# A small Pool instruction placed ahead of the accumulating row scatter in the MoE stage, with its own scratch tile

A Trainium2 kernel in raw Bass, reviewed for correctness before it was run.

## The reference

~~~python
import numpy as np
import jax
import jax.numpy as jnp
def _softmax(x, axis=-1):
    return jax.nn.softmax(x, axis=axis)
def _gelu(x):
    return jax.nn.gelu(x, approximate=True)
def _silu(x):
    return jax.nn.silu(x)
def _sigmoid(x):
    return jax.nn.sigmoid(x)
def _layernorm(x, axis=-1, eps=1e-05):
    m = jnp.mean(x, axis=axis, keepdims=True)
    v = jnp.var(x, axis=axis, keepdims=True)
    return (x - m) / jnp.sqrt(v + eps)
def _scatter_add(tgt, idx, src, axis=0):
    return tgt.at[idx].add(src)
def _segment_sum(src, seg, n):
    return jax.ops.segment_sum(src, seg, n)
kernel_name = 'mk_macaron_d1_jaxref_r8_01b902'
def setup_inputs(seed: int=0):
    np.random.seed(seed)
    _w = jnp.asarray
    def _L0_attn_setup():
        import jax, jax.numpy as jnp
        import numpy as np
        EPS = 1e-12
        def _ln(x, g, b):
            m = x.mean(-1, keepdims=True)
            v = x.var(-1, keepdims=True)
            return (x - m) / jnp.sqrt(v + EPS) * g + b
        def _shift(x):
            return jnp.pad(x[:, :-1], ((0, 0), (1, 0), (0, 0)))
        key = jax.random.key(seed)
        ks = jax.random.split(key, 20)
        B, T, H = (4, 256, 256)
        I = 4 * H
        f32 = jnp.float32
        def gamma(k):
            return 1.0 + 0.1 * jax.random.normal(k, (H,), f32)
        def beta(k):
            return 0.1 * jax.random.normal(k, (H,), f32)
        def w(k, i, o):
            return 0.02 * jax.random.normal(k, (i, o), f32)
        return {'x': jax.random.normal(ks[0], (B, T, H), f32), 'ln1_g': gamma(ks[1]), 'ln1_b': beta(ks[2]), 'ln2_g': gamma(ks[3]), 'ln2_b': beta(ks[4]), 'tm_g': gamma(ks[5]), 'tm_b': beta(ks[6]), 'time_decay': -(0.2 + jax.random.uniform(ks[7], (H,), f32)), 'time_first': jax.random.uniform(ks[8], (H,), f32), 'Wk': w(ks[9], H, H), 'Wv': w(ks[10], H, H), 'Wr': w(ks[11], H, H), 'Wo': w(ks[12], H, H), 'bo': jnp.zeros((H,), f32), 'cm_g': gamma(ks[13]), 'cm_b': beta(ks[14]), 'Wck': w(ks[15], H, I), 'Wcv': w(ks[16], I, H), 'Wcr': w(ks[17], H, H)}
    _L0_attn_in = _L0_attn_setup()
    def _L0_ffn_setup():
        import jax, jax.numpy as jnp
        import numpy as np
        B, S, D = (2, 256, 256)
        H, KV, HD = (16, 4, 128)
        E, F, TOPK = (8, 512, 2)
        THETA = 1000000.0
        EPS = 1e-05
        def rmsnorm(x, w):
            var = jnp.mean(jnp.square(x), axis=-1, keepdims=True)
            return x * jax.lax.rsqrt(var + EPS) * w
        def rope_cos_sin(seq_len):
            inv_freq = 1.0 / THETA ** (jnp.arange(0, HD, 2, dtype=jnp.float32) / HD)
            ang = jnp.arange(seq_len, dtype=jnp.float32)[:, None] * inv_freq[None, :]
            return (jnp.cos(ang)[None, :, None, :], jnp.sin(ang)[None, :, None, :])
        def apply_rope(x, cos, sin):
            x1, x2 = jnp.split(x, 2, axis=-1)
            return jnp.concatenate([x1 * cos - x2 * sin, x2 * cos + x1 * sin], axis=-1)
        def attention(x, wq, wk, wv, wo):
            b, s, _ = x.shape
            q = (x @ wq).reshape(b, s, H, HD)
            k = (x @ wk).reshape(b, s, KV, HD)
            v = (x @ wv).reshape(b, s, KV, HD)
            cos, sin = rope_cos_sin(s)
            q = apply_rope(q, cos, sin)
            k = apply_rope(k, cos, sin)
            rep = H // KV
            k = jnp.repeat(k, rep, axis=2)
            v = jnp.repeat(v, rep, axis=2)
            scores = jnp.einsum('bqhd,bkhd->bhqk', q, k) / np.sqrt(HD)
            causal = jnp.tril(jnp.ones((s, s), dtype=bool))
            scores = jnp.where(causal[None, None], scores, jnp.finfo(scores.dtype).min)
            probs = jax.nn.softmax(scores, axis=-1)
            out = jnp.einsum('bhqk,bkhd->bqhd', probs, v).reshape(b, s, H * HD)
            return out @ wo
        def moe(x, gate_w, w1, w3, w2):
            b, s, d = x.shape
            xt = x.reshape(b * s, d)
            logits = xt @ gate_w
            topv, topi = jax.lax.top_k(logits, TOPK)
            probs = jax.nn.softmax(topv, axis=-1)
            w = jnp.zeros_like(logits)
            for kk in range(TOPK):
                w = w + jax.nn.one_hot(topi[:, kk], E, dtype=logits.dtype) * probs[:, kk:kk + 1]
            out = jnp.zeros_like(xt)
            for e in range(E):
                h = jax.nn.silu(xt @ w1[e]) * (xt @ w3[e])
                out = out + w[:, e:e + 1] * (h @ w2[e])
            return out.reshape(b, s, d)
        key = jax.random.key(seed)
        ks = jax.random.split(key, 10)
        init = lambda k, shape: jax.random.normal(k, shape, jnp.float32) * 0.02
        return {'hidden_states': jax.random.normal(ks[0], (B, S, D), jnp.float32), 'norm1_w': jnp.ones((D,), jnp.float32), 'norm2_w': jnp.ones((D,), jnp.float32), 'wq': init(ks[1], (D, H * HD)), 'wk': init(ks[2], (D, KV * HD)), 'wv': init(ks[3], (D, KV * HD)), 'wo': init(ks[4], (H * HD, D)), 'gate_w': init(ks[5], (D, E)), 'w1': init(ks[6], (E, D, F)), 'w3': init(ks[7], (E, D, F)), 'w2': init(ks[8], (E, F, D))}
    _L0_ffn_in = _L0_ffn_setup()
    _d = {'L0_attn_x': _L0_attn_in['x'], 'L0_attn_ln1_g': _L0_attn_in['ln1_g'], 'L0_attn_ln1_b': _L0_attn_in['ln1_b'], 'L0_attn_ln2_g': _L0_attn_in['ln2_g'], 'L0_attn_ln2_b': _L0_attn_in['ln2_b'], 'L0_attn_tm_g': _L0_attn_in['tm_g'], 'L0_attn_tm_b': _L0_attn_in['tm_b'], 'L0_attn_time_decay': _L0_attn_in['time_decay'], 'L0_attn_time_first': _L0_attn_in['time_first'], 'L0_attn_Wk': _L0_attn_in['Wk'], 'L0_attn_Wv': _L0_attn_in['Wv'], 'L0_attn_Wr': _L0_attn_in['Wr'], 'L0_attn_Wo': _L0_attn_in['Wo'], 'L0_attn_bo': _L0_attn_in['bo'], 'L0_attn_cm_g': _L0_attn_in['cm_g'], 'L0_attn_cm_b': _L0_attn_in['cm_b'], 'L0_attn_Wck': _L0_attn_in['Wck'], 'L0_attn_Wcv': _L0_attn_in['Wcv'], 'L0_attn_Wcr': _L0_attn_in['Wcr'], 'L0_ffn_norm1_w': _L0_ffn_in['norm1_w'], 'L0_ffn_norm2_w': _L0_ffn_in['norm2_w'], 'L0_ffn_wq': _L0_ffn_in['wq'], 'L0_ffn_wk': _L0_ffn_in['wk'], 'L0_ffn_wv': _L0_ffn_in['wv'], 'L0_ffn_wo': _L0_ffn_in['wo'], 'L0_ffn_gate_w': _L0_ffn_in['gate_w'], 'L0_ffn_w1': _L0_ffn_in['w1'], 'L0_ffn_w3': _L0_ffn_in['w3'], 'L0_ffn_w2': _L0_ffn_in['w2']}
    _x0 = _d['L0_attn_x']
    _d['L0_attn_x'] = jax.random.normal(jax.random.fold_in(jax.random.key(seed), 1), (1, 1024, 256), dtype=_x0.dtype)
    del _x0
    return _d
def reference(L0_attn_x, L0_attn_ln1_g, L0_attn_ln1_b, L0_attn_ln2_g, L0_attn_ln2_b, L0_attn_tm_g, L0_attn_tm_b, L0_attn_time_decay, L0_attn_time_first, L0_attn_Wk, L0_attn_Wv, L0_attn_Wr, L0_attn_Wo, L0_attn_bo, L0_attn_cm_g, L0_attn_cm_b, L0_attn_Wck, L0_attn_Wcv, L0_attn_Wcr, L0_ffn_norm1_w, L0_ffn_norm2_w, L0_ffn_wq, L0_ffn_wk, L0_ffn_wv, L0_ffn_wo, L0_ffn_gate_w, L0_ffn_w1, L0_ffn_w3, L0_ffn_w2):
    def _L0_attn_ref(x, ln1_g, ln1_b, ln2_g, ln2_b, tm_g, tm_b, time_decay, time_first, Wk, Wv, Wr, Wo, bo, cm_g, cm_b, Wck, Wcv, Wcr):
        import jax, jax.numpy as jnp
        import numpy as np
        EPS = 1e-12
        def _ln(x, g, b):
            m = x.mean(-1, keepdims=True)
            v = x.var(-1, keepdims=True)
            return (x - m) / jnp.sqrt(v + EPS) * g + b
        def _shift(x):
            return jnp.pad(x[:, :-1], ((0, 0), (1, 0), (0, 0)))
        B, T, H = x.shape
        x1 = _ln(x, ln1_g, ln1_b)
        xln = _ln(x1, tm_g, tm_b)
        xs = _shift(xln)
        mix = xln * time_first + xs * (1.0 - time_first)
        v = xln @ Wv
        r = jax.nn.sigmoid(mix @ Wr)
        dec = jnp.exp(time_decay[None, :] * (T - 1 - jnp.arange(T))[:, None])
        vmix = jnp.einsum('bth,th->bh', v, dec)[:, None, :]
        time_out = r * (vmix @ Wo + bo)
        x2 = x + time_out
        xc = _ln(_ln(x2, ln2_g, ln2_b), cm_g, cm_b)
        xcs = _shift(xc)
        kc = jnp.square(jax.nn.relu(xcs @ Wck))
        vc = kc @ Wcv
        rc = jax.nn.sigmoid(xc @ Wcr)
        return x2 + rc * vc
    def _L0_ffn_ref(hidden_states, norm1_w, norm2_w, wq, wk, wv, wo, gate_w, w1, w3, w2):
        import jax, jax.numpy as jnp
        import numpy as np
        B, S, D = (2, 256, 256)
        H, KV, HD = (16, 4, 128)
        E, F, TOPK = (8, 512, 2)
        THETA = 1000000.0
        EPS = 1e-05
        def rmsnorm(x, w):
            var = jnp.mean(jnp.square(x), axis=-1, keepdims=True)
            return x * jax.lax.rsqrt(var + EPS) * w
        def rope_cos_sin(seq_len):
            inv_freq = 1.0 / THETA ** (jnp.arange(0, HD, 2, dtype=jnp.float32) / HD)
            ang = jnp.arange(seq_len, dtype=jnp.float32)[:, None] * inv_freq[None, :]
            return (jnp.cos(ang)[None, :, None, :], jnp.sin(ang)[None, :, None, :])
        def apply_rope(x, cos, sin):
            x1, x2 = jnp.split(x, 2, axis=-1)
            return jnp.concatenate([x1 * cos - x2 * sin, x2 * cos + x1 * sin], axis=-1)
        def attention(x, wq, wk, wv, wo):
            b, s, _ = x.shape
            q = (x @ wq).reshape(b, s, H, HD)
            k = (x @ wk).reshape(b, s, KV, HD)
            v = (x @ wv).reshape(b, s, KV, HD)
            cos, sin = rope_cos_sin(s)
            q = apply_rope(q, cos, sin)
            k = apply_rope(k, cos, sin)
            rep = H // KV
            k = jnp.repeat(k, rep, axis=2)
            v = jnp.repeat(v, rep, axis=2)
            scores = jnp.einsum('bqhd,bkhd->bhqk', q, k) / np.sqrt(HD)
            causal = jnp.tril(jnp.ones((s, s), dtype=bool))
            scores = jnp.where(causal[None, None], scores, jnp.finfo(scores.dtype).min)
            probs = jax.nn.softmax(scores, axis=-1)
            out = jnp.einsum('bhqk,bkhd->bqhd', probs, v).reshape(b, s, H * HD)
            return out @ wo
        def moe(x, gate_w, w1, w3, w2):
            b, s, d = x.shape
            xt = x.reshape(b * s, d)
            logits = xt @ gate_w
            topv, topi = jax.lax.top_k(logits, TOPK)
            probs = jax.nn.softmax(topv, axis=-1)
            w = jnp.zeros_like(logits)
            for kk in range(TOPK):
                w = w + jax.nn.one_hot(topi[:, kk], E, dtype=logits.dtype) * probs[:, kk:kk + 1]
            out = jnp.zeros_like(xt)
            for e in range(E):
                h = jax.nn.silu(xt @ w1[e]) * (xt @ w3[e])
                out = out + w[:, e:e + 1] * (h @ w2[e])
            return out.reshape(b, s, d)
        attn_out = attention(rmsnorm(hidden_states, norm1_w), wq, wk, wv, wo)
        h = hidden_states + attn_out
        out = h + moe(rmsnorm(h, norm2_w), gate_w, w1, w3, w2)
        return out
    x = L0_attn_x
    x = x + 0.5 * _L0_ffn_ref(_layernorm(x, axis=-1), L0_ffn_norm1_w, L0_ffn_norm2_w, L0_ffn_wq, L0_ffn_wk, L0_ffn_wv, L0_ffn_wo, L0_ffn_gate_w, L0_ffn_w1, L0_ffn_w3, L0_ffn_w2)
    x = x + _L0_attn_ref(_layernorm(x, axis=-1), L0_attn_ln1_g, L0_attn_ln1_b, L0_attn_ln2_g, L0_attn_ln2_b, L0_attn_tm_g, L0_attn_tm_b, L0_attn_time_decay, L0_attn_time_first, L0_attn_Wk, L0_attn_Wv, L0_attn_Wr, L0_attn_Wo, L0_attn_bo, L0_attn_cm_g, L0_attn_cm_b, L0_attn_Wck, L0_attn_Wcv, L0_attn_Wcr)
    x = x + 0.5 * _L0_ffn_ref(_layernorm(x, axis=-1), L0_ffn_norm1_w, L0_ffn_norm2_w, L0_ffn_wq, L0_ffn_wk, L0_ffn_wv, L0_ffn_wo, L0_ffn_gate_w, L0_ffn_w1, L0_ffn_w3, L0_ffn_w2)
    return x
_drawn_inputs = setup_inputs
def setup_inputs(seed=0):
    import zlib
    import numpy as np
    out = dict(_drawn_inputs(seed))
    spreads = {'L0_attn_bo': (0.0, 0.408), 'L0_ffn_norm1_w': (1.0, 0.6), 'L0_ffn_norm2_w': (1.0, 0.6)}
    factors = {'L0_attn_ln1_g': 8.0,
     'L0_attn_ln1_b': 8.0,
     'L0_attn_ln2_g': 8.0,
     'L0_attn_ln2_b': 8.0,
     'L0_attn_tm_g': 8.0,
     'L0_attn_tm_b': 8.0,
     'L0_attn_time_decay': 7.235,
     'L0_attn_time_first': 8.0,
     'L0_attn_Wr': 8.0,
     'L0_attn_cm_g': 8.0,
     'L0_attn_cm_b': 8.0,
     'L0_attn_Wck': 3.724,
     'L0_attn_Wcv': 3.359,
     'L0_attn_Wcr': 8.0,
     'L0_ffn_wq': 8.0,
     'L0_ffn_wk': 8.0,
     'L0_ffn_wv': 4.41,
     'L0_ffn_wo': 4.472,
     'L0_ffn_gate_w': 6.514,
     'L0_ffn_w1': 5.836,
     'L0_ffn_w3': 5.73,
     'L0_ffn_w2': 5.739}
    for name, (base, spread) in spreads.items():
        noise = np.random.default_rng([zlib.crc32(name.encode()), seed]).standard_normal(out[name].shape)
        drawn = base * np.exp(spread * noise) if base else spread * noise
        out[name] = jnp.asarray(drawn.astype(out[name].dtype))
    for name, factor in factors.items():
        out[name] = (out[name] * factor).astype(out[name].dtype)
    return out
~~~

## The kernel before

This version passed the check below.

Parts that the change does not touch are left out, as marked.

~~~python
from contextlib import ExitStack
import numpy as np
import concourse.bass as bass
from concourse import mybir
F32 = mybir.dt.float32
F32R = mybir.dt.float32r
BF16 = mybir.dt.bfloat16
I32 = mybir.dt.int32
U32 = mybir.dt.uint32
ALU = mybir.AluOpType
ACT = mybir.ActivationFunctionType
AX = mybir.AxisListType
P = 128
T, D = 1024, 256
NT, DC = T // P, D // P
HEADS, KVH, HD = 16, 4, 128
REP = HEADS // KVH
E, F = 8, 512
FC = F // P
TOPK = 2
NS = (TOPK * T + E * (P - 1)) // P
RI = 1024
IC = RI // P
HALF = 512
SCALE = float(1.0 / np.sqrt(HD))
EPS, EPS_RWKV = 1e-5, 1e-12
BIG = 1e30
THETA = 1000000.0
RES = 2
TURNS = NT * (NT + 1) // 2
SOFT = NT * REP
# ... lines 32 to 86 left out
        if step[0] == "scores" and step[1] == 4:
            later.append((step, ("rotated", "q1", step[2])))
        if step[:2] == ("scores", NT):
            later += [(step, ("rotated", "q0", hd)) for hd in range(REP)] + [(step, ("rotated", "k", 0))]
    for step, before in later:
        steps[step][3].append(before)
    leaves = {"scores": ["exp"], "project": ["straight"]}
    free_at = dict.fromkeys(("PE", "ACT", "DVE", "Pool"), 0.0)
    done, orders, slots = {}, {e: [] for e in free_at}, []
    while len(done) < len(steps):
        best = None
        for step, (engine, us, at, before) in steps.items():
            if step in done or any(x not in done for x in before):
                continue
            start = max([free_at[engine]] + [done[x] + (0.12 if steps[x][0] != engine else 0.07 * (engine != "PE")) for x in before])
            if step[0] in ("scores", "project") and len(slots) >= 2:
                user = slots[-2]
                left = [("v_low", user[2], 0)] if user[1] == "v" else [(what, *user[1:]) for what in leaves[user[0]]]
                if any(x not in done for x in left):
                    continue
                start = max([start] + [done[x] + 0.12 for x in left])
            rank = (max(start, free_at[engine] + SLACK[engine]), at, start)
            if best is None or rank < best[0]:
                best = (rank, start, step)
        _, start, step = best
        engine, us, _, _ = steps[step]
        done[step] = free_at[engine] = start + us
        orders[engine].append(step)
        if step[0] in ("scores", "project"):
            slots.append(step)
    if more:
        assert slots[-2:] == [("project", "v", 0), ("project", "v", 1)]
    return orders, max(done.values())
EARLY = 2
DUE = {"q1": 0.3, "q1_each": 0.7, "q0": 4.6, "q0_each": 0.5}
SLACK = {"PE": 0.1, "ACT": 0.1, "DVE": 0.1, "Pool": 0.1}
def slot_users(order):
    found, n, last = {}, 0, [None, None]
    for step in order["PE"]:
        if step[0] in ("scores", "project"):
            found[step] = (n % 2, n // 2, last[n % 2])
            last[n % 2] = step
            n += 1
    return found, n // 2
_first = [("k", 0), ("q0", 0), ("q0", 1), ("q0", 2), ("q0", 3), ("k", 1)]
def staggered(*lags):
    return [(what, *_first[n - lag]) for n in range(len(_first) + max(lag for _, lag in lags))
            for what, lag in lags if 0 <= n - lag < len(_first)]
def _softmaxes(what):
    return [(what, i, hd) for i in range(EARLY) for hd in range(REP)]
FIRST = {
    "PE": [("project", *b) for b in _first] + _softmaxes("scores") + [("project", "v", 0), ("project", "v", 1)],
    "ACT": staggered(("crossed", 0), ("qk_high", 2)) + _softmaxes("exp") + [("v_high", 0, 0), ("v_high", 1, 0)],
    "DVE": [step for step in staggered(("straight", 0), ("qk_sum", 1), ("qk_low", 2)) if step[0] != "qk_low" or _first.index(step[1:]) % 2]
           + _softmaxes("max") + [("v_low", 0, 0), ("v_low", 1, 0)],
    "Pool": [step for step in staggered(("times_sines", 0), ("qk_low", 2)) if step[0] != "qk_low" or not _first.index(step[1:]) % 2],
}
C_KEY, C_THR, C_BEFORE, C_SLOT = 0, 8, 72, 136
C_TOKEN = C_SLOT + NS * E
C_ALL = C_TOKEN + NT + 1
ROW = D + 2
def constants():
    inv = (1.0 / THETA ** (np.arange(0, HD, 2, dtype=np.float32) / np.float32(HD))).astype(np.float32)
    ang = np.arange(T, dtype=np.float32)[None, :] * inv[:, None]
    cos, sin = np.cos(ang).astype(np.float32), np.sin(ang).astype(np.float32)
    rope = np.concatenate([np.concatenate([cos, cos]), np.concatenate([-sin, sin])], axis=1)
    ident = np.eye(P, dtype=np.float32)
    r = np.arange(P)
    mask = np.where(r[None, :] <= r[:, None], 0.0, -BIG).astype(np.float32)
    before = (r[:, None] < r[None, :]).astype(np.float32)
    small = np.zeros((P, C_ALL), np.float32)
    e = np.arange(E)
    small[:, C_KEY:C_KEY + E] = E - e
    small[:, C_THR:C_THR + E * E] = np.tile(P * e, E)
    small[:, C_BEFORE:C_BEFORE + E * E] = (e[None, :] < e[:, None]).ravel()
    small[:, C_SLOT:C_TOKEN] = np.repeat(np.arange(NS), E)
    small[:, C_TOKEN:] = r[:, None] + P * np.arange(NT + 1)
    left = np.tile((T - 1 - np.arange(T, dtype=np.float32))[None, :], (P, 1))
    return {
        "c_rope": np.ascontiguousarray(rope, np.float32),
        "c_square": np.ascontiguousarray(np.concatenate([ident, mask, before], axis=1)),
        "c_small": small,
        "c_left": np.ascontiguousarray(left, np.float32),
    }
def macaron(nc, a, out, scratch):
    xs_dram, sum_dram, xsave_dram = scratch
    with ExitStack() as ctx:
        def sb(name, shape, dt=F32, c=ctx):
            return c.enter_context(nc.sbuf_tensor(name, shape, dt))
        def sem(name):
            return ctx.enter_context(nc.semaphore(name))
        ps = ctx.enter_context(nc.psum_tensor("ps", [P, 8, 512], F32))
        h = sb("h", [P, NT, D])
        rope = sb("rope", [P, 2, T])
        with ExitStack() as phase:
            sb("x_place", [P, NT, D], c=phase)
            xs = sb("xs", [P, 2, ROW], c=phase)
            ys = sb("ys", [P, 2, D], c=phase)
            xsT = sb("xsT", [P, 2, 2, DC, P], F32R, c=phase)
            hid = sb("hid", [P, 2, F], c=phase)
            hidT = sb("hidT", [P, 2, 2, F], F32R, c=phase)
        with ExitStack() as phase:
            sb("x_place_too", [P, NT, D], c=phase)
            kT_low0 = sb("kT_low0", [P, IC // 2, HALF], F32R, c=phase)
            kT_high = sb("kT_high", [P, IC, HALF], F32R, c=phase)
        probs = sb("probs", [P, 2, REP, T])
        flat = probs[:].rearrange("p a b t -> p (a b t)")
        x = flat[:, 0:NT * D].rearrange("p (t d) -> p t d", t=NT)
        y = flat[:, NT * D:2 * NT * D].rearrange("p (t d) -> p t d", t=NT)
        rows_out = flat[:, NT * D:NT * D + TOPK * NT * ROW].rearrange("p (k t w) -> p k t w", k=TOPK, t=NT)
        gated = flat[:, 0:2 * F].rearrange("p (b n) -> p b n", b=2)
        square = sb("square", [P, 3, P])
        ident = square[:, 0, :]
        square16 = sb("square16", [P, 3, P], BF16)
        ones16 = sb("ones16", [P, P], BF16)
        ones = sb("ones", [P, P])
        small = sb("small", [P, C_ALL])
        cols = sb("cols", [P, 2, 8])
        gate = sb("gate", [P, DC, E])
        blank = sb("blank", [P, ROW])
        slot_token = sb("slot_token", [P, 2], U32)
        slot_weight = sb("slot_weight", [P, 2])
        stats = sb("stats", [P, NT, 6])
        meanvar = sb("meanvar", [P, NT, 2])
        mean = sb("mean", [P, NT])
        var = sb("var", [P, 2, NT])
        std = sb("std", [P, 2, NT])
        rstd = sb("rstd", [P, 2, NT])
        negmax = sb("negmax", [P, 8])
        rowsum = sb("rowsum", [P, 4 * REP])
        rowinv = sb("rowinv", [P, 4 * REP])
        with ExitStack() as phase:
            sb("resident", [P, RES, 3 * DC * F], c=phase)
            tokT = sb("tokT", [P, 2, DC, T], F32R, c=phase)
            keysT = sb("keysT", [P, 2, T], F32R, c=phase)
            values = sb("values", [P, 2, NT, HD], F32R, c=phase)
            queriesT = sb("queriesT", [P, 2, REP, T], F32R, c=phase)
            straight = sb("straight", [P, 2, HALF], c=phase)
            crossed = sb("crossed", [P, 2, HALF], c=phase)
            probsT = sb("probsT", [P, 3, 2, REP * P], F32R, c=phase)
            attnT = sb("attnT", [P, 2, 2, REP * P], F32R, c=phase)
            w_in = sb("w_in", [P, DC, REP * HD + 2 * HD], c=phase)
            w_qkv = sb("w_qkv", [P, 2, DC, REP * HD + 2 * HD], F32R, c=phase)
            wo_in = sb("wo_in", [P, REP, D], c=phase)
            w_o = sb("w_o", [P, 2, REP, D], F32R, c=phase)
        with ExitStack() as phase:
            experts = sb("experts", [P, E, 3 * DC * F], c=phase)
            w1 = experts[:, :, 0:DC * F].rearrange("p e (c n) -> p e c n", c=DC)
            w3 = experts[:, :, DC * F:2 * DC * F].rearrange("p e (c n) -> p e c n", c=DC)
            w2 = experts[:, :, 2 * DC * F:].rearrange("p e (c n) -> p e c n", c=FC)
            logits = sb("logits", [P, NT, E], c=phase)
            work = sb("work", [P, NT, E], c=phase)
            pick = sb("pick", [P, 2, NT, E], c=phase)
            both = sb("both", [P, NT, E], BF16, c=phase)
            top = sb("top", [P, 2, NT], c=phase)
            key = sb("key", [P, NT], c=phase)
            wts = sb("wts", [P, 2, NT], c=phase)
            count = sb("count", [P, E], c=phase)
            cube = sb("cube", [P, NS, E], c=phase)
            tiles = sb("tiles", [P, E], c=phase)
            first = sb("first", [P, E], c=phase)
            slotf = sb("slotf", [P, 2, NT], c=phase)
            slot = sb("slot", [P, 2, NT], U32, c=phase)
            ownerf = sb("ownerf", [P, NS], c=phase)
            owner = sb("owner", [P, NS], I32, c=phase)
            with ExitStack() as tiles_phase:
                parts13 = sb("parts13", [P, 2, 2, 2 * DC * F], F32R, c=tiles_phase)
                parts2 = sb("parts2", [P, 2, 2, FC * D], F32R, c=tiles_phase)
            xT = sb("xT", [P, DC, 1 + T], c=phase)
            kT_low1 = sb("kT_low1", [P, IC // 2, HALF], F32R, c=phase)
            Wv = sb("Wv", [P, DC, D], c=phase)
            Wr = sb("Wr", [P, DC, D], c=phase)
            Wo = sb("Wo", [P, DC, D], c=phase)
            Wck = sb("Wck", [P, DC, RI], c=phase)
            Wcv = sb("Wcv", [P, IC, D], c=phase)
            Wcr = sb("Wcr", [P, DC, D], c=phase)
            rows = sb("rows", [P, 5, D], c=phase)
        with ExitStack() as phase:
            sb("resident_too", [P, RES, 3 * DC * F], c=phase)
            mixT = sb("mixT", [P, DC, T], c=phase)
            decay = sb("decay", [P, HALF], c=phase)
            vsum = sb("vsum", [P, 4], c=phase)
            vmix = sb("vmix", [P, 2], c=phase)
            vwide = sb("vwide", [P, DC, P], c=phase)
            u = sb("u", [P, D], c=phase)
            rg = sb("rg", [P, 2, HALF], c=phase)
            ck_parts = sb("ck_parts", [P, 2, DC, RI], F32R, c=phase)
            cv_parts = sb("cv_parts", [P, 2, IC, D], F32R, c=phase)
            cr_parts = sb("cr_parts", [P, 2, DC, D], F32R, c=phase)
            xT_parts = sb("xT_parts", [P, 2, DC, 1 + T], F32R, c=phase)
        relu = mixT[:].rearrange("p c (k n) -> p (c k) n", k=2)
        crossed4 = flat[:, 0:NT * D].rearrange("p (k n) -> p k n", k=4)
        straight4 = flat[:, NT * D:2 * NT * D].rearrange("p (k n) -> p k n", k=4)
        left = y
        leftv = flat[:, NT * D:NT * D + T]
        N1, N2, TMG, TMB, CMG, CMB, TF, TD = range(8)
        S = {}
        for name in (
            "square_in consts_in experts_in x_in cols_in blank_set blank_out pad_out qkv_in wo_in rwkv_in left_in saved x_back stored "
            "h_ready owner_ready dve_step consts_ready var_ready std_ready y_ready turned xT_ready "
            "w_split wo_split projected_qk projected_v cross_ready straight_ready rotated qk_ready v_high v_low "
            "sines_in qk_sum qk_high "
            "tokT_high tokT_low scores_ready max_ready exp_done rowinv_ready pool_step "
            "turn_done probsT_high probsT_low pv_done attnT_high attnT_low squared out_ps out_added xT_clear "
            "logits_ps routing_ps routed pick_ready scattered gap_ready gap_exp "
            "rstd_ready rows_copied base_ready base_out meta_ready added sum_in_first sum_in_last "
            "xs_turned xsT_high xsT_ready up_done silu_done hid_ready hid_turned hidT_high hidT_ready down_done ys_ready "
            "w13_high w13_low w2_high w2_low "
            "mix_ready v_done decay_done decay_used vw_ready u_done u_ready r_done r_ready r_used ck_done ck_relu ck_sq "
            "rows_in shift_ready gained scaled biased kT_high kT_ready ck_split ck_split_low xT_high xT_low "
            "cv_done cv_sig cv_used x_final out_ready"
        ).split():
            S[name] = sem(name)
        xs_in = [sem("xs_in_even"), sem("xs_in_odd")]
        PAR = [(NS + 1) // 2, NS // 2]
        x_dram = a["L0_attn_x"].rearrange("a (t p) d -> p (a t) d", p=P)
        out_dram = out.rearrange("a (t p) d -> p (a t) d", p=P)
        xsave = xsave_dram.rearrange("(t p) d -> p t d", p=P)
        xs_tiles = xs_dram.rearrange("(n p) d -> p n d", p=P)
        sums = sum_dram.rearrange("(t p) d -> p t d", p=P)
        wq_d = a["L0_ffn_wq"].rearrange("(c p) (g n) -> p c g n", p=P, g=KVH)
        wk_d = a["L0_ffn_wk"].rearrange("(c p) (g n) -> p c g n", p=P, g=KVH)
        wv_d = a["L0_ffn_wv"].rearrange("(c p) (g n) -> p c g n", p=P, g=KVH)
        wo_d = a["L0_ffn_wo"].rearrange("(g r p) d -> p g r d", p=P, g=KVH)
        def chunks(name):
            return a[name].rearrange("(c p) n -> p c n", p=P)
        def column(name):
            return a[name].rearrange("(c p) -> p c", p=P)
        def softmax_n(gg, i, hd):
            return gg * SOFT + i * REP + hd
        ORDERS = {more: group_order(more)[0] for more in (True, False)}
        TURN_OF = [0, 4]
        class Group:
            def __init__(self, f, g, order):
                self.gg = f * KVH + g
                self.users, _ = slot_users(order)
                self.first = first = order is FIRST
                self.qk0 = 10 * KVH * f + (0 if first else 6 + 10 * g)
                self.qk = {}
                for step in order["PE"]:
                    if step[0] == "project" and step[1] != "v":
# ... lines 328 to 376 left out
                        load_expert(e)
                    blank_slots(0)
                    sp.dma_start(sums[:, NT, :], blank[:, 0:D]).then_inc(S["pad_out"], 16)
                else:
                    sp.wait_ge(S["ck_split_low"], 3)
                    sp.wait_ge(S["r_done"], NT // 2)
                    sp.wait_ge(S["u_done"], 1)
                    load(0)
                    sp.wait_ge(S["x_final"], 1)
                    sp.dma_start(xsave, x).then_inc(S["saved"], 16)
                    blank_slots(1)
                with sp.Fori(1, KVH) as g:
                    sp.wait_ge(S["w_split"], 2 * (f * KVH + g))
                    sp.wait_ge(S["wo_split"], 2 * (f * KVH + g))
                    load(g)
            def load_xs(k, par):
                sp.dma_start(xs[:, par, :], xs_tiles[:, bass.ds(2 * k + par, 1), :]).then_inc(xs_in[par], 16)
            def moe(f):
                sp.wait_ge(S["out_ps"], 2 * NT * KVH * (f + 1))
                sp.wait_ge(S["squared"], NT * (f + 1))
                sp.dma_start(x, x_dram if f == 0 else xsave).then_inc(S["x_back"], 16)
                for e in range(RES, E):
                    load_expert(e)
                sp.wait_ge(S["base_ready"], f + 1)
                sp.dma_start(sums[:, 0:NT, :], h[:]).then_inc(S["base_out"], 16)
                sp.wait_ge(S["scattered"], 16 * 16 * (f + 1))
                for par in range(2):
                    load_xs(0, par)
                with sp.Fori(0, (NS - 3) // 2) as k:
                    for par in range(2):
                        sp.wait_ge(S["meta_ready"], NS * f + 2 * k + par + 1)
                        load_xs(k + 1, par)
                sp.wait_ge(S["meta_ready"], NS * f + NS - 2)
                load_xs((NS - 1) // 2, 0)
                sp.wait_ge(S["added"], 16 * NS * (f + 1))
                if f == 0:
                    sp.dma_start(x[:, 0:NT // 2, :], sums[:, 0:NT // 2, :]).then_inc(S["sum_in_first"], 16)
                    sp.dma_start(x[:, NT // 2:, :], sums[:, NT // 2:NT, :]).then_inc(S["sum_in_last"], 16)
                    for n, name in enumerate(("ln1_g", "ln1_b", "ln2_g", "ln2_b", "bo")):
                        sp.dma_start(rows[:, n, :], a["L0_attn_" + name].rearrange("(a d) -> a d", a=1)
                                     .broadcast_to([P, D])).then_inc(S["rows_in"], 16)
                    for tile, src in ((Wv, "L0_attn_Wv"), (Wr, "L0_attn_Wr"), (Wo, "L0_attn_Wo"),
                                      (Wck, "L0_attn_Wck"), (Wcv, "L0_attn_Wcv"), (Wcr, "L0_attn_Wcr")):
                        sp.dma_start(tile[:], chunks(src)).then_inc(S["rwkv_in"], 16)
            attention_weights(0)
            moe(0)
            sp.wait_ge(S["turned"], 3 * NT)
            sp.dma_start(leftv, a["c_left"]).then_inc(S["left_in"], 16)
            attention_weights(1)
            sp.wait_ge(S["saved"], 16)
            moe(1)
            sp.dma_start(out.rearrange("a t d -> (a t) d"), sum_dram[0:T, :]).then_inc(S["stored"], 16)
            sp.wait_ge(S["stored"], 16)
        @block.gpsimd
        def _(pool):
            pool.wait_ge(S["consts_ready"], 1)
            pool.wait_ge(S["consts_in"], 16 * 3)
            def split(g_n, dst, src, arrived, need, signal):
                pool.wait_ge(S[arrived], need * (g_n + 1))
                one = ones[:, 0:1].rearrange("p (a b) -> p a b", a=1).broadcast_to([P, src.shape[1], src.shape[2]])
                pool.tensor_tensor(dst[:, 0], src, one, ALU.mult).then_inc(S[signal], 1)
                pool.wait_ge(S[signal], 2 * g_n + 1)
                pool.tensor_tensor(dst[:, 1], src, dst[:, 0].bitcast(F32), ALU.subtract).then_inc(S[signal], 1)
            def group(f, g, order):
                grp = Group(f, g, order)
                for what, i, k in order["Pool"]:
                    if what == "wo_split":
                        continue
                    if what == "w_split":
                        pool.wait_ge(S["projected_qk"], grp.qk_n(("q1", REP - 1)) + 1)
                        split(grp.gg + 1, w_qkv, w_in[:], "qkv_in", 48, "w_split")
                        continue
                    _, half, dst = qk_place(i, k)
                    n, (direct, across) = grp.qk_n((i, k)), grp.terms((i, k))
                    if what == "qk_low":
                        pool.wait_ge(S["qk_high"], len(_first) * f + grp.qk[i, k] + 1)
                        if grp.qk[i, k] or f:
                            pool.wait_ge(S["qk_ready"], n)
                        pool.tensor_tensor(dst[:, 1], direct, dst[:, 0].bitcast(F32), ALU.subtract
                                           ).then_inc(S["qk_ready"], 1)
                        continue
                    pool.wait_ge(S["cross_ready"], n + 1)
                    if what == "times_sines":
                        pool.tensor_tensor(across, across, rope[:, 1, half * HALF:(half + 1) * HALF], ALU.mult
                                           ).then_inc(S["sines_in"], 1)
                        continue
                    r = n - len(_first) * (f + 1)
                    pool.tensor_tensor(across, across, rope[:, 1, half * HALF:(half + 1) * HALF], ALU.mult
                                       ).then_inc(S["rotated"], 1)
                    pool.wait_ge(S["rotated"], 3 * r + 1)
                    pool.wait_ge(S["straight_ready"], n + 1)
                    pool.tensor_tensor(dst[:, 0], direct, across, ALU.add).then_inc(S["rotated"], 1)
                    pool.wait_ge(S["rotated"], 3 * r + 2)
                    pool.tensor_tensor(direct, direct, across, ALU.add).then_inc(S["rotated"], 1)
                    pool.wait_ge(S["rotated"], 3 * r + 3)
                    pool.tensor_tensor(dst[:, 1], direct, dst[:, 0].bitcast(F32), ALU.subtract).then_inc(S["qk_ready"], 1)
                if order is ORDERS[True]:
                    pool.wait_ge(S["out_ps"], 2 * NT * (grp.gg + 1))
                    split(grp.gg + 1, w_o, wo_in[:], "wo_in", 16, "wo_split")
            def first_weights(f):
                pool.wait_ge(S["w_split"], 2 * KVH * f + 1)
                pool.tensor_tensor(w_qkv[:, 1], w_in[:], w_qkv[:, 0].bitcast(F32), ALU.subtract).then_inc(S["w_split"], 1)
            def attention(f):
                if f == 0:
                    first_weights(f)
                group(f, 0, FIRST)
                if f == 0:
                    split(f * KVH, w_o, wo_in[:], "wo_in", 16, "wo_split")
                with pool.Fori(0, KVH - 1) as g:
                    group(f, g, ORDERS[True])
                group(f, KVH - 1, ORDERS[False])
            def split_w2(f, tau, par):
                e = pool.value_load(owner[0:1, bass.ds(tau, 1)], min_val=0, max_val=E - 1)
                pool.wait_ge(S["w2_high"], NS * f + tau + 1)
                pool.tensor_tensor(parts2[:, par, 1], experts[:, bass.ds(e, 1), 2 * DC * F:], parts2[:, par, 0].bitcast(F32),
                                   ALU.subtract).then_inc(S["w2_low"], 1)
            def add_rows(f, tau, par):
                pool.wait_ge(S["ys_ready"], NS * f + tau + 1)
                if not isinstance(tau, int) or NS * f + tau > 0:
                    pool.wait_ge(S["added"], 16 * (NS * f + tau))
                pool.indirect_dma_start(
                    out=sum_dram, out_offset=bass.IndirectOffsetOnAxis(ap=slot_token[:, par:par + 1], axis=0),
                    in_=ys[:, par, :], in_offset=None, compute_op=ALU.add).then_inc(S["added"], 16)
            def moe(f):
                pool.wait_ge(S["routed"], f + 1)
                pool.wait_ge(S["blank_out"], 16 * (f + 1))
                pool.wait_ge(S["rows_copied"], f + 1)
                for t in range(NT):
                    for k in range(TOPK):
                        pool.indirect_dma_start(
                            out=xs_dram, out_offset=bass.IndirectOffsetOnAxis(ap=slot[:, k, t:t + 1], axis=0),
                            in_=rows_out[:, k, t, :], in_offset=None).then_inc(S["scattered"], 16)
                pool.wait_ge(S["owner_ready"], f + 1)
                split_w2(f, 0, 0)
                pool.wait_ge(S["base_out"], 16 * (f + 1))
                if f == 0:
                    pool.wait_ge(S["pad_out"], 16)
                split_w2(f, 1, 1)
                add_rows(f, 0, 0)
                split_w2(f, 2, 0)
                add_rows(f, 1, 1)
                with pool.Fori(1, (NS - 1) // 2) as k:
                    split_w2(f, 2 * k + 1, 1)
                    add_rows(f, 2 * k, 0)
                    split_w2(f, 2 * k + 2, 0)
                    add_rows(f, 2 * k + 1, 1)
                add_rows(f, NS - 1, 0)
            def add_bias(k):
                for t in range(NT):
                    pool.wait_ge(S["scaled"], NT * (k // 2) + t + 1)
                    pool.tensor_tensor(y[:, t, :], y[:, t, :], rows[:, k, :], ALU.add).then_inc(S["biased"], 1)
            def rwkv():
                pool.wait_ge(S["rows_in"], 16 * 5)
                add_bias(1)
                for n, (parts, weights) in enumerate(((ck_parts, Wck), (cv_parts, Wcv), (cr_parts, Wcr))):
                    pool.wait_ge(S["ck_split"], n + 1)
                    pool.tensor_tensor(parts[:, 1], weights[:], parts[:, 0].bitcast(F32), ALU.subtract
                                       ).then_inc(S["ck_split_low"], 1)
                add_bias(3)
                pool.wait_ge(S["xT_high"], 1)
                pool.tensor_tensor(xT_parts[:, 1, :, 0:1], xT[:, :, 0:1], xT_parts[:, 0, :, 0:1].bitcast(F32), ALU.subtract
                                   ).then_inc(S["xT_low"], 1)
                for t in range(NT):
                    place = slice(1 + t * P, 1 + (t + 1) * P)
                    pool.wait_ge(S["xT_high"], t + 2)
                    pool.tensor_tensor(xT_parts[:, 1, :, place], xT[:, :, place], xT_parts[:, 0, :, place].bitcast(F32),
                                       ALU.subtract).then_inc(S["xT_low"], 1)
                first_weights(1)
                split(KVH, w_o, wo_in[:], "wo_in", 16, "wo_split")
            attention(0)
            moe(0)
            rwkv()
            attention(1)
            moe(1)
        @block.scalar
        def _(act):
            n_std = [0]
            def sqrt(k=1):
                n_std[0] += 1
                act.wait_ge(S["var_ready"], n_std[0])
                act.activation(std[:, 0:k, :], var[:, 0:k, :], ACT.Sqrt).then_inc(S["std_ready"], 1)
            def group(f, g, order):
                grp = Group(f, g, order)
                gg = grp.gg
                for what, i, k in order["ACT"]:
                    if what == "crossed":
                        n, (_, across), s = grp.qk_n((i, k)), grp.terms((i, k)), grp.slot(("project", i, k))
                        scale = SCALE if i == "k" else 1.0
                        act.wait_ge(S["projected_qk"], n + 1)
                        if order is FIRST and grp.qk[i, k] >= 4:
                            act.wait_ge(S["qk_sum"], len(_first) * f + grp.qk[i, k] - 3)
                        elif order is not FIRST:
                            act.wait_ge(S["qk_ready"], n - 1)
                        act.activation(across[0:64, :], ps[64:128, 2 * s, :], ACT.Copy, scale=scale)
                        act.activation(across[64:128, :], ps[0:64, 2 * s, :], ACT.Copy, scale=scale
                                       ).then_inc(S["cross_ready"], 1)
                    if what == "qk_high":
                        (direct, _), (_, _, dst) = grp.terms((i, k)), qk_place(i, k)
                        act.wait_ge(S["qk_sum"], len(_first) * f + grp.qk[i, k] + 1)
                        act.activation(dst[:, 0], direct, ACT.Copy).then_inc(S["qk_high"], 1)
                    if what == "v_high":
                        s = grp.slot(("project", "v", i))
                        act.wait_ge(S["projected_v"], grp.v0 + i + 1)
                        if order is not FIRST:
                            act.wait_ge(S["pv_done"], NT * (gg + 1))
                        act.activation(values[:, 0, 4 * i:4 * i + 4, :], ps[:, 2 * s, :].rearrange("p (t n) -> p t n", t=4),
                                       ACT.Copy).then_inc(S["v_high"], 1)
                    if what == "exp":
                        n, w, slot_n = softmax_n(gg, i, k), (i % NT + 1) * P, grp.slot(("scores", i, k))
                        m, r = (i % 2) * REP + k, (i % 4) * REP + k
                        act.wait_ge(S["max_ready"], n + 1)
                        act.activation(probs[:, i % 2, k, 0:w],
                                       ps[:, 2 * slot_n:2 * slot_n + 2, :].rearrange("p b n -> p (b n)")[:, 0:w], ACT.Exp,
                                       bias=negmax[:, m:m + 1], accum_out=rowsum[:, r:r + 1]).then_inc(S["exp_done"], 1)
                    if what == "high":
                        m = turns_before(i) + k
                        act.wait_ge(S["turn_done"], TURNS * gg + m + 1)
                        act.activation(probsT[:, m % 3, 0, :], ps[:, 4 + m % 2, :], ACT.Copy).then_inc(S["probsT_high"], 1)
                    if what == "attn_high":
                        act.wait_ge(S["pv_done"], NT * gg + i + 1)
                        act.activation(attnT[:, i % 2, 0, :], ps[:, 6 + i % 2, :], ACT.Copy).then_inc(S["attnT_high"], 1)
            def first_weights(f):
                act.wait_ge(S["qkv_in"], 48 * (KVH * f + 1))
                act.activation(w_qkv[:, 0], w_in[:], ACT.Copy).then_inc(S["w_split"], 1)
            def attention(f):
                if f == 0:
                    first_weights(f)
                for t in range(NT):
                    act.wait_ge(S["h_ready"], NT * f + t + 1)
                    act.activation(y[:, t, :], h[:, t, :], ACT.Copy, scale=rstd[:, 1, t:t + 1]).then_inc(S["y_ready"], 1)
                if f == 0:
                    act.wait_ge(S["cols_in"], 16 * 8)
                for t in range(NT):
                    act.wait_ge(S["turned"], NT * TURN_OF[f] + t + 1)
                    for c in range(DC):
                        last = act.activation(tokT[:, 0, c, t * P:(t + 1) * P], ps[:, 4 + t % 4, c * P:(c + 1) * P],
                                              ACT.Copy, scale=cols[:, c, N1:N1 + 1])
                    last.then_inc(S["tokT_high"], 1)
                if f:
                    act.wait_ge(S["saved"], 16)
                group(f, 0, FIRST)
# ... lines 618 to 744 left out
        def _(dve):
# ... lines 746 to 784 left out
            def take_turned(gain, bias=None):
                u0 = NT * n_turn[0]
                n_turn[0] += 1
                for t in range(NT):
# ... lines 789 to 797 left out
                    last.then_inc(S["xT_ready"], 1)
            dve.memset(ones[:], 1.0)
            dve.memset(ones16[:], 1.0)
            link(dve.memset(blank[:], 0.0))
# ... lines 802 to 1032 left out
            def rwkv():
# ... lines 1034 to 1057 left out
                for c in range(DC):
                    dve.tensor_scalar(vwide[:, c, :], ones[:], vmix[:, c:c + 1], None, ALU.mult).then_inc(S["vw_ready"], 1)
                dve.wait_ge(S["u_done"], 1)
                link(dve.tensor_tensor(u[:], ps[:, 0, 0:D], rows[:, 4, :], ALU.add))
# ... lines 1062 to 1348 left out
_INS = ["L0_attn_x", "L0_attn_ln1_g", "L0_attn_ln1_b", "L0_attn_ln2_g", "L0_attn_ln2_b", "L0_attn_tm_g",
# ... lines 1350 to 1353 left out
def kernel(**inputs):
# ... lines 1355 to 1360 left out
    for name, value in given.items():
        v = np.ascontiguousarray(value)
        arrays[f"in_{name}_dram"] = v
        args[name] = nc.dram_tensor(f"in_{name}_dram", v.shape, mybir.dt.from_np(v.dtype), kind="ExternalInput").ap()
    out = nc.dram_tensor("out_dram", (1, T, D), F32, kind="ExternalOutput").ap()
    scratch = (nc.dram_tensor("xs_dram", (NS * P, ROW), F32, kind="Internal").ap(),
               nc.dram_tensor("sum_dram", (T + P, D), F32, kind="Internal").ap(),
               nc.dram_tensor("xsave_dram", (T, D), F32, kind="Internal").ap())
# ... lines 1369 to 1372 left out
~~~

## The change

The MoE stage adds each expert tile's output rows into `sum_dram` with an accumulating indirect DMA from the Pool queue, and successive scatters must not overlap. The change puts a one-column Pool multiply between the waits on `ys_ready` and `added` and the DMA. A real engine instruction then stands behind those waits before descriptor generation starts. Its result goes to a new scratch tile, `gatekeeper`, which nothing reads, so the numbers are meant to stay the same.

~~~diff
--- before.py
+++ after.py
@@ -203,8 +203,9 @@
         small = sb("small", [P, C_ALL])
         cols = sb("cols", [P, 2, 8])
         gate = sb("gate", [P, DC, E])
         blank = sb("blank", [P, ROW])
+        gatekeeper = sb("gatekeeper", [P, 1])
         slot_token = sb("slot_token", [P, 2], U32)
         slot_weight = sb("slot_weight", [P, 2])
         stats = sb("stats", [P, NT, 6])
         meanvar = sb("meanvar", [P, NT, 2])
@@ -493,8 +494,9 @@
             def add_rows(f, tau, par):
                 pool.wait_ge(S["ys_ready"], NS * f + tau + 1)
                 if not isinstance(tau, int) or NS * f + tau > 0:
                     pool.wait_ge(S["added"], 16 * (NS * f + tau))
+                pool.tensor_tensor(gatekeeper[:], ones[:, 0:1], ones[:, 0:1], ALU.mult)
                 pool.indirect_dma_start(
                     out=sum_dram, out_offset=bass.IndirectOffsetOnAxis(ap=slot_token[:, par:par + 1], axis=0),
                     in_=ys[:, par, :], in_offset=None, compute_op=ALU.add).then_inc(S["added"], 16)
             def moe(f):
~~~

## The check

The check is the build for the chip, then a run in the instruction-level simulator with its race detector on. The run must end, and the outputs must be finite and agree with the reference within bounds. The ways it can end:

A. it passes
B. a data race: two accesses to the same memory (SBUF, PSUM or DRAM) that nothing orders, a PSUM bank conflict among them
C. a semaphore race: a wait that different increments can meet, or an increment or clear that is not ordered with a wait and can change what the wait sees
D. deadlock or hang: instructions wait on each other for ever, whether the build finds the cycle, the simulator stops, or the run times out
E. NaN or inf turns up in an output or on the way
F. wrong values: finite, but they differ from the reference by more than the check allows
G. a read of memory that was never written or still holds another tile's data, or an access out of bounds
H. the build refuses the kernel: no space, an operand or instruction that the hardware rules do not allow, or a check of the builder such as low-precision accumulation
I. the chip stops the program with an error

## The review, before the run

**Riskiest: `gatekeeper` itself.** It is one [P, 1] tile with a single buffer, written by every `add_rows` call. NS = (2048 + 1016) // 128 = 23. Each pass makes calls for tau 0 and 1, then 2 to 21 in the `Fori(1, 11)`, then 22. That is 23 writes per pass and 46 in all, each to the same bytes. The instruction has no `.then_inc`, so no semaphore reports its completion directly.

Call the write for tile tau G(tau). The question is what orders G(0) before G(1). Pool's order is `split_w2(0)`, `split_w2(1)`, G(0), DMA(0), `split_w2(2)`, G(1).
- G(1) waits for `ys_ready` >= 2. Tile 1's down projection needs the low half of w2 from `split_w2(1)`, which Pool issued before G(0). That chain says nothing about G(0).
- `split_w2(2)` comes after G(0) and increments `w2_low`, but Pool does not wait on `w2_low`. The increment returns to Pool first through tile 2's `ys_ready`, which guards G(2).
- The `w2_high` wait inside `split_w2(2)` is met by another engine's work and does not depend on G(0).
- G(1) waits for `added` >= 16, which is DMA(0) landing. DMA(0) neither reads nor writes `gatekeeper`. It is issued after G(0) in program order, but no wait makes it depend on G(0) having finished.

The same holds for every adjacent pair in the loop. G(tau) and G(tau+2) are ordered through `w2_low` and `ys_ready`, but G(tau) and G(tau+1) have only program order on Pool. The Trainium skill's GPSIMD Engine Reference says that an instruction's completion gates only what waits on its semaphore and does not hold back the next Pool instruction.

On silicon, each core writes its own partitions with the same value, so the result is harmless. A detector that asks for a completion wait would still report two unordered writes.

The old code suggests that such waits are required. In the rotation, `pool.wait_ge(S["rotated"], 3 * r + 2)` stands before `direct` is overwritten. The only hazard it closes is Pool's own earlier read of `direct`. `split` likewise waits on its own signal between its two Pool instructions.

**Main doubt.** The detector may accept in-order writes by one engine. It may also treat the completed Pool-issued DMA as covering the Pool instruction before it. Either would make this version pass.

**Checked and found safe.**
- Source: `ones` is set by a DVE memset, Pool waits for `consts_ready` before anything else, and `split` already reads the same column.
- Operands: all three are fp32 [128, 1] in SBUF starting at partition 0. Pool already runs `tensor_tensor` with `ALU.mult`, and no PSUM is touched.
- Space: persistent tiles take about 55.4 KB per partition and the largest phase (experts, small tiles, split parts) about 149.9 KB. The total is near 205.3 KB against the roughly 208 KiB (212,992 B) that the skill's SBUF page gives as usable. Four bytes, or a padded 32, fit.
- Aliasing: `gatekeeper` is allocated after `probs` and before the three large phases. `x_place` and `probs` keep their overlap, and the phases shift together.
- Semaphores: no increment or wait count changes. `added` still rises by 16 per tile, and SP's `16 * NS * (f + 1)` is unchanged.
- Deadlock: the new instruction waits on nothing, so it adds no cycle.
- Scatter: the `ys`, `slot_token` and `sum_dram` accesses and their waits are as before, so the accumulating DMAs stay serial.
- Numerics: 1.0 × 1.0 goes to a tile nobody reads, so no output can change or become NaN.

**Least trust:** `pool.tensor_tensor(gatekeeper[:], ones[:, 0:1], ones[:, 0:1], ALU.mult)`, a repeated write to one buffer with no completion signal.

Chances: A 36%, B 57%, C 2%, D 1%, E 0.5%, F 0.5%, G 1%, H 1.5%, I 0.5%.

Forecast: B.

## The result

The version failed with a data race.

~~~text
RaceCondition: Single-core race (core 0)
WRITE(gatekeeper) without proper synchronization with prior op WRITE(gatekeeper) which is Pool instruction #184, but this WRITE is only synchronized with Pool instructions through #183.
Prior Instruction I-677 :  PL TensorTensor wait:S[ys_ready]>=1 out=[dt.float32@gatekeeper_set:[[1, 128], [1, 1]]] in=[dt.float32@ones_set:[[128, 128], [1, 1]], dt.float32@ones_set:[[128, 128], [1, 1]]] op=AluOpType.mult 
Current Instruction I-702 :  PL TensorTensor wait:S[added]>=16 out=[dt.float32@gatekeeper_set:[[1, 128], [1, 1]]] in=[dt.float32@ones_set:[[128, 128], [1, 1]], dt.float32@ones_set:[[128, 128], [1, 1]]] op=AluOpType.mult 
~~~

## The repair

A later version passed the same check. Against the failing version:

~~~diff
--- before.py
+++ after.py
@@ -284,19 +284,19 @@
         S = {}
         for name in (
             "square_in consts_in experts_in x_in cols_in blank_set blank_out pad_out qkv_in wo_in rwkv_in left_in saved x_back stored "
             "h_ready owner_ready dve_step consts_ready var_ready std_ready y_ready turned xT_ready "
             "w_split wo_split projected_qk projected_v cross_ready straight_ready rotated qk_ready v_high v_low "
             "sines_in qk_sum qk_high "
             "tokT_high tokT_low scores_ready max_ready exp_done rowinv_ready pool_step "
             "turn_done probsT_high probsT_low pv_done attnT_high attnT_low squared out_ps out_added xT_clear "
             "logits_ps routing_ps routed pick_ready scattered gap_ready gap_exp "
-            "rstd_ready rows_copied base_ready base_out meta_ready added sum_in_first sum_in_last "
+            "rstd_ready rows_copied base_ready base_out meta_ready gate_open added sum_in_first sum_in_last "
             "xs_turned xsT_high xsT_ready up_done silu_done hid_ready hid_turned hidT_high hidT_ready down_done ys_ready "
             "w13_high w13_low w2_high w2_low "
             "mix_ready v_done decay_done decay_used vw_ready u_done u_ready r_done r_ready r_used ck_done ck_relu ck_sq "
             "rows_in shift_ready gained scaled biased kT_high kT_ready ck_split ck_split_low xT_high xT_low "
             "cv_done cv_sig cv_used x_final out_ready"
         ).split():
             S[name] = sem(name)
         xs_in = [sem("xs_in_even"), sem("xs_in_odd")]
         PAR = [(NS + 1) // 2, NS // 2]
@@ -489,19 +489,20 @@
             def split_w2(f, tau, par):
                 e = pool.value_load(owner[0:1, bass.ds(tau, 1)], min_val=0, max_val=E - 1)
                 pool.wait_ge(S["w2_high"], NS * f + tau + 1)
                 pool.tensor_tensor(parts2[:, par, 1], experts[:, bass.ds(e, 1), 2 * DC * F:], parts2[:, par, 0].bitcast(F32),
                                    ALU.subtract).then_inc(S["w2_low"], 1)
             def add_rows(f, tau, par):
                 pool.wait_ge(S["ys_ready"], NS * f + tau + 1)
                 if not isinstance(tau, int) or NS * f + tau > 0:
                     pool.wait_ge(S["added"], 16 * (NS * f + tau))
-                pool.tensor_tensor(gatekeeper[:], ones[:, 0:1], ones[:, 0:1], ALU.mult)
+                    pool.wait_ge(S["gate_open"], NS * f + tau)
+                pool.tensor_tensor(gatekeeper[:], ones[:, 0:1], ones[:, 0:1], ALU.mult).then_inc(S["gate_open"], 1)
                 pool.indirect_dma_start(
                     out=sum_dram, out_offset=bass.IndirectOffsetOnAxis(ap=slot_token[:, par:par + 1], axis=0),
                     in_=ys[:, par, :], in_offset=None, compute_op=ALU.add).then_inc(S["added"], 16)
             def moe(f):
                 pool.wait_ge(S["routed"], f + 1)
                 pool.wait_ge(S["blank_out"], 16 * (f + 1))
                 pool.wait_ge(S["rows_copied"], f + 1)
                 for t in range(NT):
                     for k in range(TOPK):
~~~

## Which parts matter

Each of these was run through the same check:

- only the part of the repair at lines 293 to 293 (from `"rstd_ready rows_copied base_ready base_out meta_ready added sum_in_fi`) of the failing version: failed with a data race, as before

## Why

The fault is one line in `add_rows`:

`pool.tensor_tensor(gatekeeper[:], ones[:, 0:1], ones[:, 0:1], ALU.mult)`

Every call writes the same [P, 1] tile, and the instruction carries no `.then_inc`. No semaphore therefore says when the write has finished, so the next write of the tile needs some other signal that reaches back to this one. None does.

**The pair in the message.** Both accesses can be matched to calls by their waits. I-677 has `wait:S[ys_ready]>=1`. That is tile 0 of pass 0, since `NS * f + tau + 1` is 1 and the `added` wait is skipped when `NS * f + tau` is 0. I-702 has `wait:S[added]>=16`, which is `16 * (NS * f + tau)` for tile 1 of pass 0. These are the first two calls, both outside the `Fori`.

**Why nothing orders them.** Pool's code order is `split_w2(f, 1, 1)`, `add_rows(f, 0, 0)`, `split_w2(f, 2, 0)`, `add_rows(f, 1, 1)`. The second gate waits on two things.
- `ys_ready` >= 2 means tile 1's rows are ready. That depends on tile 1's low half of w2, which `split_w2(f, 1, 1)` produced and signalled through `w2_low`. This split stands just before the first gate in Pool's code.
- `added` >= 16 means that the first scatter has landed. The scatter follows the first gate in program order, but it neither waits on it nor touches `gatekeeper`.

The tool states the result: the second write is "only synchronized with Pool instructions through #183", and the earlier write is #184. The known frontier stops one instruction short of the gate. That fits #183 being the `ALU.subtract` instruction of `split_w2(f, 1, 1)`, although the consumer of `w2_low` is in lines left out. The message also shows that the detector does not take the finished DMA as proof that the Pool instruction before it finished, nor accept program order on Pool.

**The repair.** The gate gains `.then_inc(S["gate_open"], 1)`, and before it comes `pool.wait_ge(S["gate_open"], NS * f + tau)`. Exactly `NS * f + tau` gates precede the gate for tile `tau` of pass `f`. Each wait is therefore met only when all of them have completed. At the start of pass 1 it asks for 23, which is the full count of pass 0. The very first call skips the wait, and no earlier write exists.

This adds a real completion wait, so it cures the ordering fault rather than hiding it.

**Which lines count.** Adding the name `gate_open` to the semaphore list (line 293) was run alone and failed with the same race, as it must, since nobody increments or waits on it. The work is done by the wait and the increment in `add_rows`. They need each other: an increment without a wait orders nothing, and a wait without increments would never be met (neither run). They also need the name, because `S["gate_open"]` must exist (not run without it).

**Not settled.** The tool reports only the first pair, so whether the later adjacent pairs would each be reported is not shown. The same argument applies to those within a pass. Between the last gate of pass 0 and the first of pass 1, Pool waits on signals of its own later instructions, as in `split`, so it does not apply to that pair.

## On a chip

Probably only the checker objects: every gate writes 1.0 × 1.0 to a tile that the change adds and nothing reads, so either order of the writes leaves the same bytes. In the detector's view no wait orders the two instructions as wholes, and the Trainium skill's GPSIMD Engine Reference says a Pool instruction's completion gates only what waits on its semaphore and does not hold back the next one. It adds that each core serves its own 16 partitions of every instruction and starts the next one when it has finished its share, so both writes of a given byte come from one core in turn. The rest rests on the code; no chip run is shown.

## The review in hindsight

The forecast was right, and it named the line, the tile and the pair of calls. The deciding step was to follow each wait of the second gate back to what it proves. The review found that `ys_ready` >= 2 reaches back only to `split_w2(1)`, and that "DMA(0) neither reads nor writes `gatekeeper`". The tool's "only synchronized with Pool instructions through #183" says the same thing in numbers.

The open doubt was whether the detector accepts in-order writes by one engine, or lets a completed Pool-issued DMA cover the instruction before it. The result answers no to both here. The review already held the best printed evidence on the first question: Pool waits on `rotated` at `3 * r + 2`, a signal Pool itself raises, before it overwrites `direct`. The 36% left on a pass could have been smaller on that ground, but this is a matter of weight and not a wrong step.

## What to carry to other kernels

When an instruction is added to a hand-synchronized kernel, treat its output as a buffer with a writer and a next writer, even if nothing reads it. If it runs more than once, find the wait that proves the previous write completed; program order on Pool does not, and the detector did not let a later DMA's completion stand in for it. A scratch tile with one buffer and no `.then_inc` on its writer is the pattern to look for. When a wait is added to match, check that its value equals the number of earlier increments, across passes as well as within one.
